# A change to a kernel

A Trainium2 kernel in raw Bass. Each change is traced through the code before it is run; then its result is given, and at the end why.

## The inputs

From the reference program:

~~~python
kernel_name = 'mk_prb_d1_jaxref_r8_fd708a'
_drawn_inputs = setup_inputs
def setup_inputs(seed: int=0):
    np.random.seed(seed)
    _w = jnp.asarray
    def _L0_attn_setup():
        import jax, jax.numpy as jnp
        import numpy as np
        N_HEADS = 16
        LOCAL_WINDOW = 64
        ROPE_BASE = 10000.0
        def _rotate_half(x):
            x1 = x[..., 0::2]
            x2 = x[..., 1::2]
            return jnp.stack((-x2, x1), axis=-1).reshape(x.shape)
        def _rope_cache(T, hd, dtype):
            half = hd // 2
            inv_freq = 1.0 / ROPE_BASE ** (jnp.arange(half, dtype=dtype) / half)
            t = jnp.arange(T, dtype=dtype)
            freqs = t[:, None] * inv_freq[None, :]
            cos = jnp.repeat(jnp.cos(freqs), 2, axis=-1)
            sin = jnp.repeat(jnp.sin(freqs), 2, axis=-1)
            return (cos, sin)
        key = jax.random.key(seed)
        k1, k2, k3, k4 = jax.random.split(key, 4)
        B, T, C = (2, 256, 128)
        x = jax.random.normal(k1, (B, T, C), dtype=jnp.float32)
        Wqkv = jax.random.normal(k2, (3 * C, C), dtype=jnp.float32) * 0.02
        Wproj = jax.random.normal(k3, (C, C), dtype=jnp.float32) * 0.02
        bproj = jax.random.normal(k4, (C,), dtype=jnp.float32) * 0.02
        return {'x': x, 'Wqkv': Wqkv, 'Wproj': Wproj, 'bproj': bproj}
    _L0_attn_in = _L0_attn_setup()
    def _L0_ffn_setup():
        import jax, jax.numpy as jnp
        import numpy as np
        NUM_EXPERTS = 8
        TOP_K = 2
        D = 128
        H = 4 * D
        B, S = (4, 256)
        key = jax.random.key(seed)
        ks = jax.random.split(key, 8)
        s = 0.02
        return {'x': jax.random.normal(ks[0], (B, S, D), dtype=jnp.float32), 'gate_w': jax.random.normal(ks[1], (NUM_EXPERTS, D), dtype=jnp.float32) * s, 'gate_b': jnp.zeros((NUM_EXPERTS,), dtype=jnp.float32), 'w1': jax.random.normal(ks[2], (NUM_EXPERTS, D, H), dtype=jnp.float32) * s, 'b1': jnp.zeros((NUM_EXPERTS, H), dtype=jnp.float32), 'w2': jax.random.normal(ks[3], (NUM_EXPERTS, H, D), dtype=jnp.float32) * s, 'b2': jnp.zeros((NUM_EXPERTS, D), dtype=jnp.float32)}
    _L0_ffn_in = _L0_ffn_setup()
    _d = {'L0_attn_x': _L0_attn_in['x'], 'L0_attn_Wqkv': _L0_attn_in['Wqkv'], 'L0_attn_Wproj': _L0_attn_in['Wproj'], 'L0_attn_bproj': _L0_attn_in['bproj'], 'L0_ffn_gate_w': _L0_ffn_in['gate_w'], 'L0_ffn_gate_b': _L0_ffn_in['gate_b'], 'L0_ffn_w1': _L0_ffn_in['w1'], 'L0_ffn_b1': _L0_ffn_in['b1'], 'L0_ffn_w2': _L0_ffn_in['w2'], 'L0_ffn_b2': _L0_ffn_in['b2']}
    _x0 = _d['L0_attn_x']
    _d['L0_attn_x'] = jax.random.normal(jax.random.fold_in(jax.random.key(seed), 1), (32, 256, 128), dtype=_x0.dtype)
    del _x0
    return _d
def setup_inputs(seed=0):
    import zlib
    import numpy as np
    out = dict(_drawn_inputs(seed))
    spreads = {'L0_ffn_gate_b': (0.0, 0.1), 'L0_ffn_b1': (0.0, 0.48), 'L0_ffn_b2': (0.0, 0.1)}
    factors = {'L0_attn_Wqkv': 6.39, 'L0_attn_Wproj': 6.27, 'L0_attn_bproj': 2.773}
    for name, (base, spread) in spreads.items():
        noise = np.random.default_rng([zlib.crc32(name.encode()), seed]).standard_normal(out[name].shape)
        drawn = base * np.exp(spread * noise) if base else spread * noise
        out[name] = jnp.asarray(drawn.astype(out[name].dtype))
    for name, factor in factors.items():
        out[name] = (out[name] * factor).astype(out[name].dtype)
    return out
~~~

## The kernel

This version passes the check below. Parts that the changes do not touch are left out, as marked.

~~~python
import concourse.bass as bass
from concourse import mybir
from contextlib import ExitStack
ENGINES = ("tensor", "vector", "scalar", "gpsimd", "sync")
class Queues:
    def __init__(self, sems):
        self.sems = sems
        self.count = {name: 0 for name in sems}
        self.lists = {e: [] for e in ENGINES}
        self.waited = {e: {} for e in ENGINES}
    def wait(self, eng, *marks):
        for mark in marks:
            if mark is None:
                continue
            name, value = mark
            if self.waited[eng].get(name, 0) < value:
                self.waited[eng][name] = value
                self.lists[eng].append(("wait", name, value))
    def put(self, eng, fn, *marks, inc=True):
        self.wait(eng, *marks)
        if not inc:
            self.lists[eng].append(("run", fn, None, 0))
            return None
        self.count[eng] += 1
        self.lists[eng].append(("run", fn, eng, 1))
        return (eng, self.count[eng])
    def dma(self, eng, sem, fn, *marks):
        self.wait(eng, *marks)
        self.count[sem] += 16
        self.lists[eng].append(("run", fn, sem, 16))
        return (sem, self.count[sem])
    def emit(self, name, eng):
        for what, *rest in self.lists[name]:
            if what == "wait":
                eng.wait_ge(self.sems[rest[0]], rest[1])
            else:
                fn, sem, n = rest
# ... lines 38 to 40 left out
def attention_moe_kernel(nc, x, wqkv, wproj, bproj, gate_w, gate_b, w1, b1, w2, b2, cf, cb, out):
# ... lines 42 to 44 left out
    ALU = mybir.AluOpType
    ACT = mybir.ActivationFunctionType
    AX = mybir.AxisListType
    P = 128
    NT = 64
    NB = 32
    NE = 8
    SL = 256
    NS = 64 + 7
    F = 512
    NEG = -3.0e38
    EPS = 1e-5
    SCALE = 8.0 ** -0.5
    NV = 6
    GRP = 8
    Dst = [nc.dram_tensor(f"stack_{i}", (2, 6, P, 256), bf16).ap() for i in range(3)]
    Xs = nc.dram_tensor("slots_x", (NS * SL, P), f32).ap()
    Ys = nc.dram_tensor("slots_y", (NS * SL, P), f32).ap()
    ctx = ExitStack()
    with ctx:
        def sb(name, shape, dt=f32):
            return ctx.enter_context(nc.sbuf_tensor(name, shape, dt))
        xr = sb("xr", [P, NT, P])
        xn = sb("xn", [P, NT, P])
        xnT = sb("xnT", [P, NT * P])
        wq_s = sb("wq_s", [P, 384])
        wp_s = sb("wp_s", [P, P])
        gw_s = sb("gw_s", [P, NE])
        bp_s = sb("bp_s", [P, P])
        gb_s = sb("gb_s", [P, NE])
        cf_s = sb("cf_s", [P, 128 + 1024 + 8 + NS])
        cb_s = sb("cb_s", [P, 7 * 128], bf16)
        identf = cf_s[:, 0:128]
# ... lines 78 to 81 left out
        identb = cb_s[:, 0:128]
# ... lines 83 to 86 left out
        bst = sb("bst", [P, 2, 6])
        mv = sb("mv", [P, NT, 2])
        nw = sb("nw", [P, 3, GRP])
        rs = sb("rs", [P, NT])
        ra = sb("ra", [P, 2, 256])
        rb = sb("rb", [P, 2, 256])
        rc = sb("rc", [P, 2, 256])
        sp = sb("sp", [P, 2, 2, 3, 256], bf16)
        r1 = sb("r1", [P, 2, 512])
        Qs = sb("Qs", [P, 3, 8 * 256], bf16)
        Ks = sb("Ks", [P, 3, 8 * 256], bf16)
        V = sb("V", [P, NV, 3, 16, 9])
        mx = sb("mx", [P, 2, 16])
        mr = sb("mr", [P, 2, 16])
        ms = sb("ms", [P, 2, 48], bf16)
        mT = sb("mT", [48, 2, P], bf16)
        PT = sb("PT", [P, 2, 1024])
# ... lines 104 to 107 left out
        w1b = sb("w1b", [P, 2, F])
        w2b = sb("w2b", [P, 2, F])
        b1b = sb("b1b", [P, 2, 4])
        b2b = sb("b2b", [P, 2, P])
        xs = sb("xs", [P, 3, 2, P])
        xsT = sb("xsT", [P, 2, SL])
        hb = sb("hb", [P, 2, 4, SL])
        yb = sb("yb", [P, 2, 2, P])
        G = sb("G", [P, NT * NE])
        t1, t2 = w1b[:, 0, :], w1b[:, 1, :]
        tot, inc_ = w2b[:, 0, :], w2b[:, 1, :]
        zer = hb[:, 0, :, :].rearrange("p a b -> p (a b)")
        oh1 = hb[:, 1, 0:2, :].rearrange("p a b -> p (a b)")
        oh2 = hb[:, 1, 2:4, :].rearrange("p a b -> p (a b)")
        Mb = sb("Mb", [P, NT * NE], bf16)
        m1 = sb("m1", [P, NT])
# ... lines 124 to 128 left out
        pos = sb("pos", [P, 2, NT], i32)
        c8 = sb("c8", [P, 6, NE])
        ones8 = sb("ones8", [P, NT])
        te = sb("te", [P, 2, NS])
# ... lines 133 to 136 left out
        ps = ctx.enter_context(nc.psum_tensor("ps", [P, 8, 512], f32))
        names = list(ENGINES[:4]) + ["d_c", "d_xr"] + [f"d_x{g}" for g in range(NT // GRP)] \
            + ["d_z", "d_sc0", "d_sc1"] \
            + [f"d_w{i}" for i in range(3)] + [f"d_r{i}" for i in range(3)] + [f"d_m{i}" for i in range(2)] \
            + [f"d_e{i}" for i in range(3)] + [f"d_ew{i}" for i in range(2)] + [f"d_ey{i}" for i in range(2)] \
            + [f"d_g{i}" for i in range(2)] + [f"d_o{i}" for i in range(2)]
        sems = {n: ctx.enter_context(nc.semaphore("s_" + n)) for n in names}
        Q = Queues(sems)
        block = ctx.enter_context(nc.Block())
        bank = {b: [] for b in range(8)}
        def mm(o, l, r, start=True, stop=True, marks=(), inc=False):
            return Q.put("tensor", lambda e: e.matmul(o, l, r, start=start, stop=stop, skip_group_check=True),
                         *marks, inc=inc)
        def tr(o, i, ident, marks=(), inc=False):
            return Q.put("tensor", lambda e: e.transpose(o, i, ident), *marks, inc=inc)
        def act(o, i, f, marks=(), **kw):
            return Q.put("scalar", lambda e: e.activation(o, i, f, **kw), *marks)
        def tt(eng, o, a, b, op, *marks):
            return Q.put(eng, lambda e: e.tensor_tensor(o, a, b, op), *marks)
        def ts(eng, o, a, s1, s2, op0, op1, *marks):
            return Q.put(eng, lambda e: e.tensor_scalar(o, a, s1, s2, op0, op1), *marks)
        def ts1(eng, o, a, s1, op0, *marks):
            return Q.put(eng, lambda e: e.tensor_scalar(o, a, s1, None, op0), *marks)
        def stt(eng, o, a, s, b, op0, op1, *marks):
            return Q.put(eng, lambda e: e.scalar_tensor_tensor(out=o, in0=a, scalar=s, in1=b, op0=op0, op1=op1),
                         *marks)
        def cp(eng, o, i, *marks):
            return Q.put(eng, lambda e: e.tensor_copy(o, i), *marks)
        d_c = None
# ... lines 166 to 173 left out
        d_b = Q.put("scalar", lambda e: e.activation(cb_s[:], cb_f, ACT.Copy), d_c)
        k0 = Q.put("vector", lambda e: e.memset(zer[:], 0.0))
        vset = Q.put("gpsimd", lambda e: e.memset(V[:].rearrange("p a b h d -> p (a b h) d")[:, :, 8:9], 1.0))
        bank[4] = [Q.put("vector", lambda e: e.memset(ps[:, 4, :], 0.0))]
# ... lines 178 to 180 left out
        d_z = None
        NZ = NS * SL // 1024
# ... lines 183 to 186 left out
        if rem:
            d_z = Q.dma("sync", "d_z", lambda e: e.dma_start(
                Xs[NZ * 1024:NS * SL, :].rearrange("(p j) c -> p (j c)", p=P), zer[:, 0:rem]), k0)
        xn_done, xr_done, xT_done = {}, {}, {}
        gate_done = None
        stat = {}
        for g in range(NT // GRP):
            us = range(g * GRP, (g + 1) * GRP)
            agg = None
            for u in us:
                a = Q.put("vector", lambda e, u=u: e.bn_stats(bst[:, u % 2, :], xr[:, u, :]),
                          d_x[g], stat.get(u - 2))
                agg = stat[u] = Q.put("vector", lambda e, u=u: e.bn_aggr(mv[:, u, :], bst[:, u % 2, :]), a)
            u0 = g * GRP
            var = mv[:, u0:u0 + GRP, 1]
            y, a_, b_ = nw[:, 0, :], nw[:, 1, :], rs[:, u0:u0 + GRP]
            k = ts1("vector", a_, var, EPS, ALU.add, agg)
            k = ts1("vector", y.bitcast(i32), a_.bitcast(i32), 1, ALU.logical_shift_right, k)
            k = ts("vector", b_.bitcast(i32), y.bitcast(i32), -1.0, float(0x5f3759df), ALU.mult, ALU.add, k)
            for it in range(4):
                k = tt("vector", y, b_, b_, ALU.mult, k)
                k = tt("vector", y, y, a_, ALU.mult, k)
                k = ts("vector", y, y, -0.5, 1.5, ALU.mult, ALU.add, k)
                k = tt("vector", b_, b_, y, ALU.mult, k)
            for u in us:
                eng = "vector" if u % 2 else "gpsimd"
                xn_done[u] = ts(eng, xn[:, u, :], xr[:, u, :], mv[:, u, 0:1], rs[:, u:u + 1],
                                ALU.subtract, ALU.mult, k)
            for u in us:
                xr_done[u] = tt("gpsimd", xr[:, u, :], xr[:, u, :], bp_s[:], ALU.add, xn_done[u], d_c)
            for q in range(GRP // 4):
                b = (g * (GRP // 4) + q) % 4
                for j in range(4):
                    u = u0 + 4 * q + j
                    k = tr(ps[:, b, j * P:(j + 1) * P], xn[:, u, :], identf, [xn_done[u], d_c, *bank[b]], inc=(j == 3))
                uu = u0 + 4 * q
                e = act(xnT[:, uu * P:(uu + 4) * P], ps[:, b, :], ACT.Copy, [k])
                bank[b] = [e]
                for j in range(4):
                    u = uu + j
                    xT_done[u] = e
                    gate_done = mm(ps[:, 4, u * NE:(u + 1) * NE], xnT[:, u * P:(u + 1) * P], gw_s[:],
                                   marks=[e, *bank[4]], inc=True)
        def b64(ap):
            return ap.unsqueeze(1).broadcast_to((P, NT, NE))
        def b8(ap):
            return ap.unsqueeze(2).broadcast_to((P, NT, NE))
        def v3(t):
            return t[:].rearrange("p (t e) -> p t e", e=NE)
        def route():
            nonlocal_bank = []
            k = Q.put("vector", lambda e: e.tensor_tensor(v3(G), ps[:, 4, :].rearrange("p (t e) -> p t e", e=NE),
                                                          b64(gb_s[:]), ALU.add), gate_done, d_c)
            bank[4] = [k]
            io = ts1("vector", c8[:, 5, :], iota8, -8.0, ALU.add)
            def pick(src, mtop, oh, k):
                k = Q.put("vector", lambda e: e.reduce_max(mtop[:], v3(src), AX.X), k)
                mk = k
                k = tt("vector", v3(t1), v3(src), b8(mtop[:]), ALU.is_equal, k)
# ... lines 246 to 283 left out
            for ex in range(1, NE - 1):
                k = stt("vector", te[:, ex % 2, :], starts, c8[:, 4, ex:ex + 1], te[:, (ex - 1) % 2, :],
                        ALU.is_ge, ALU.add, k)
            kte = cp("vector", tei[:], te[:, (NE - 2) % 2, :], k)
            return kpos, kp, kte
        kpos, kp, kte = route()
        nsc = [0, 0]
        def scatter(u, n):
            i = (2 * u + n) % 2
            nsc[i] += 1
            return Q.dma("gpsimd", f"d_sc{i}", lambda e: e.indirect_dma_start(
                out=Xs, out_offset=bass.IndirectOffsetOnAxis(ap=pos[:, n, u:u + 1], axis=0),
                in_=xn[:, u, :], in_offset=None), kpos, d_z, xn_done[u])
        rope_done, qk_done, split_done, stw, stk, vdone = {}, {}, {}, {}, {}, {}
        mT_done, mload, exp_done, pv_done, st_done, red_done, os_done = {}, {}, {}, {}, {}, {}, {}
        msp, mx_done, att_done, s_done, trq = {}, {}, {}, {}, {}
        rbd, r1d, mrd, rcp, ysd, yTd, ph = {}, {}, {}, {}, {}, {}, {}
        def qkv(u):
            b, t = divmod(u, 2)
            c0 = u * P
            k = mm(ps[:, 5, 0:384], xnT[:, c0:c0 + P], wq_s[:], marks=[xT_done[u], d_c, *bank[5]], inc=(t == 0))
            if t == 1:
                k = mm(ps[:, 5, 384:512], xnT[:, c0 - 64:c0 + 64], wq_s[:, 256:384], inc=True)
            s = u % 2
            qk = ps[:, 5, 0:256].rearrange("p (a i r h) -> p a i r h", a=2, i=4, r=2)
            a = tt("vector", ra[:, s, :], ps[:, 5, 0:256], cosT[:, t, :], ALU.mult, k, rope_done.get(u - 2))
            bo = rb[:, s, :].rearrange("p (a r h) -> p a r h", a=8, r=2)
            so = sinT[:, t, :].rearrange("p (a r h) -> p a r h", a=8, r=2)
            qs = ps[:, 5, 0:256].rearrange("p (a r h) -> p a r h", a=8, r=2)
            b0 = tt("vector", bo[:, :, 0, :], qs[:, :, 1, :], so[:, :, 0, :], ALU.mult)
            b1_ = tt("vector", bo[:, :, 1, :], qs[:, :, 0, :], so[:, :, 1, :], ALU.mult)
            vb = b % NV
            if t == 0:
                v = act(V[:, vb, 0, :, 0:8], ps[:, 5, 256:384].rearrange("p (h d) -> p h d", d=8), ACT.Copy,
                        [k, vset, pv_done.get((2 * (b - NV) + 1, 1)), b1_])
            else:
                v = act(V[:, vb, 1:3, :, 0:8], ps[:, 5, 256:512].rearrange("p (a h d) -> p a h d", a=2, d=8),
                        ACT.Copy, [k, vset, b1_])
            vdone[u] = v
            bank[5] = [b1_, v]
            rope_done[u] = tt("gpsimd", rc[:, s, :], ra[:, s, :], rb[:, s, :], ALU.add, b1_, trq.get(u - 2))
            rbd[u] = b1_
        def qkt(b):
            for t in range(2):
# ... lines 328 to 338 left out
            bank[6] = [r]
            rv = r1[:, s, :].rearrange("p (a t) -> p a t", a=2)
            mid = cp("gpsimd", sp[:, s, :, 1, :], rv, r, stw.get(b - 2))
            lo = tt("gpsimd", sp[:, s, :, 2, :], rv, sp[:, s, :, 1, :], ALU.subtract, mid)
            split_done[b] = lo
            D = Dst[b % 3]
# ... lines 345 to 351 left out
        def load(b):
            s = b % 3
            D = Dst[b % 3]
            for a, T in ((0, Qs), (1, Ks)):
                Dv = D[a].rearrange("s (d h) t -> (s d) (h t)", h=16)
                for g in range(2):
                    stk[b] = Q.dma("sync", f"d_r{s}", lambda e, g=g, T=T, Dv=Dv: e.dma_start(
                        T[64 * g:64 * g + 48, s, :], Dv[:, g * 2048:(g + 1) * 2048]),
                        stw[b], kset, st_done.get((2 * (b - 3) + 1, 1)))
        def scores(u, g):
# ... lines 362 to 368 left out
            for c in range(2):
                for h4 in range(4):
                    hh = 4 * c + h4
                    for blk in range(2):
                        j = 2 * t + blk
                        w0 = max(0, 64 * (j - 1))
                        k = mm(ps[64 * blk:64 * blk + 64, c, h4 * P:(h4 + 1) * P],
                               Qs[p0:p0 + 48, s, hh * 256 + 64 * j:hh * 256 + 64 * j + 64],
                               Ks[p0:p0 + 48, s, hh * 256 + w0:hh * 256 + w0 + P], False, True,
# ... lines 378 to 382 left out
            if g == 1:
                s2 = u % 2
                mv3 = ms[:, s2, :]
                h_ = cp("gpsimd", mv3[:, 0:16], mx[:, s2, :], m, mT_done.get(u - 2))
                r = tt("gpsimd", mr[:, s2, :], mx[:, s2, :], mv3[:, 0:16], ALU.subtract, h_, msp.get(u - 2))
                mrd[u] = r
                m_ = cp("gpsimd", mv3[:, 16:32], mr[:, s2, :], r)
                msp[u] = tt("gpsimd", mv3[:, 32:48], mr[:, s2, :], mv3[:, 16:32], ALU.subtract, m_)
        def shift(u):
            b, t = divmod(u, 2)
            s2 = u % 2
            pb = ps[0:48, 7, 0:64].bitcast(bf16)
            k = tr(pb, ms[:, s2, :], identb, [msp[u], *bank[7], d_b], inc=True)
            mT_done[u] = k
            c = act(mT[:, s2, :], pb, ACT.Copy, [k, mload.get(u - 2)])
            bank[7] = [c]
            for g in range(2):
                for part in range(3):
                    mload[u] = Q.dma("sync", f"d_m{s2}", lambda e, g=g, part=part: e.dma_start(
                        Qs[64 * g + 48 + part:64 * g + 49 + part, b % 3, :].rearrange(
                            "p (h t) -> p h t", h=8)[:, :, t * P:(t + 1) * P],
                        mT[16 * part + 8 * g:16 * part + 8 * g + 8, s2, :]),
                        c, st_done.get((2 * (b - 3) + 1, 1)))
        def scoresT(u, g):
            b, t = divmod(u, 2)
            s = b % 3
            p0 = 64 * g
            for c in range(2):
                o = ps[:, 2 + c, :].rearrange("p (h q) -> p h q", h=4)
                mm(o, identb, maskT[t].unsqueeze(1).broadcast_to((P, 4, P)), True, False,
                   [*bank[2 + c], mload[u], stk[b]])
            for c in range(2):
                for h4 in range(4):
                    hh = 4 * c + h4
                    wins = [(0, 0, P)] if t == 0 else [(64, 128, 64), (128, 192, 64)]
                    for w, q0, n in wins:
                        k = mm(ps[:, 2 + c, h4 * P + q0 - t * P:h4 * P + q0 - t * P + n],
                               Ks[p0:p0 + 51, s, hh * 256 + w:hh * 256 + w + P],
                               Qs[p0:p0 + 51, s, hh * 256 + q0:hh * 256 + q0 + n], False, True,
                               inc=(hh == 7 and (w, q0, n) == wins[-1]))
            st_done[(u, g)] = k
            i = (2 * u + g) % 2
            e = act(PT[:, i, :], ps[:, 2:4, :].rearrange("p c k -> p (c k)"), ACT.Exp,
                    [k, pv_done.get((u - 1, g))], scale=SCALE)
            bank[2] = bank[3] = [e]
            exp_done[(u, g)] = e
        def pv(u, g):
            b, t = divmod(u, 2)
            i = (2 * u + g) % 2
            vb = b % NV
            for hh in range(8):
                h = 8 * g + hh
                s_, j_ = divmod(h, 4)
                wins = [(0, 0, P)] if t == 0 else [(2, 0, 64), (1, 64, 64)]
                for w, q0, n in wins:
                    k = mm(ps[32 * j_:32 * j_ + 9, 4, s_ * P + q0:s_ * P + q0 + n],
                           V[:, vb, w, h, :], PT[:, i, hh * P + q0:hh * P + q0 + n],
                           marks=[exp_done[(u, g)], vdone[2 * b + t], *(bank[4] if g == 0 else [])],
                           inc=(hh == 7 and (w, q0, n) == wins[-1]))
            pv_done[(u, g)] = k
            if g == 1:
                os_done[u] = act(Os[:, u % 2, :], ps[:, 4, :], ACT.Copy, [k, rcp.get(u - 2)])
                bank[4] = [os_done[u]]
        def out_a(u):
            s = u % 2
            for j in range(4):
                k = tr(ps[:, 6, j * P:(j + 1) * P], Os[:, s, j * P:(j + 1) * P], identf, [os_done[u], *bank[6]],
                       inc=(j == 3))
            rcp[u] = k
            ov = ps[:, 6, :].rearrange("p (h d) -> p h d", d=32)
            r = Q.put("vector", lambda e: e.reciprocal(rd[:, s, :], ov[:, :, 8]), k, ysd.get(u - 2))
            ysd[u] = y = tt("vector", ys[:, s, :].rearrange("p (h d) -> p h d", d=8), ov[:, :, 0:8],
                            rd[:, s, :].unsqueeze(2).broadcast_to((P, 16, 8)), ALU.mult, r, yTd.get(u - 2))
            bank[6] = [y]
        def out_b(u):
            s = u % 2
            k = tr(ps[:, 7, 0:P], ys[:, s, :], identf, [ysd[u], *bank[7]], inc=True)
            yTd[u] = k
            c = act(yT[:, s, :], ps[:, 7, 0:P], ACT.Copy, [k, ph.get(u - 2)])
            bank[7] = [c]
        def out_c(u):
            s = u % 2
            c = bank[7]
            k = mm(ps[:, 7, 128:256], yT[:, s, :], wp_s[:], marks=[*c], inc=True)
            ph[u] = k
            att_done[u] = tt("vector", xr[:, u, :], ps[:, 7, 128:256], xr[:, u, :], ALU.add, k, xr_done[u])
            bank[7] = [att_done[u]]
        xsT_done, xs_ld, w_ld, gel, y_done, h_done, s1_done, s2_done, xt_pe = {}, {}, {}, {}, {}, {}, {}, {}, {}
        y_st = {}
        bankH = {"last": None}
        def eload(i, first):
            def loads(e):
                return e.dma_start(xs[:, i % 3, :, :], Xs[i * SL:(i + 1) * SL, :].rearrange("(s p) c -> p s c", p=P))
            xs_ld[i] = Q.dma("sync", f"d_e{i % 3}", loads, *first, xt_pe.get(i - 3))
        def wload(i):
            s = i % 2
            vals = {}
            def la(e):
                vals["e"] = e.value_load(tei[0:1, i:i + 1], min_val=0, max_val=NE - 1)
                return e.dma_start(w1b[:, s, :], w1[bass.ds(vals["e"], 1), :, :].rearrange("a p f -> p (a f)"))
            def lb(e):
                return e.dma_start(w2b[:, s, :], w2[bass.ds(vals["e"], 1), :, :].rearrange("a (p c) d -> p (a c d)", c=4))
            def lc(e):
                return e.dma_start(b1b[:, s, :], b1[bass.ds(vals["e"], 1), :].rearrange("a (p c) -> p (a c)", c=4))
            def ld(e):
                return e.dma_start(b2b[:, s, :], b2[bass.ds(vals["e"], 1), :].broadcast_to((P, P)))
            Q.dma("sync", f"d_ew{s}", la, kte, s1_done.get(i - 2))
            Q.dma("sync", f"d_ew{s}", lb, s2_done.get(i - 2))
            Q.dma("sync", f"d_ew{s}", lc, gel.get((i - 2, 3)))
            w_ld[i] = Q.dma("sync", f"d_ew{s}", ld, y_done.get(i - 2))
        def etr(i):
            s = i % 2
            bk = 6 + s
            for j in range(2):
                k = tr(ps[:, bk, j * P:(j + 1) * P], xs[:, i % 3, j, :], identf, [xs_ld[i], *bank[bk]], inc=(j == 1))
            xt_pe[i] = k
            xsT_done[i] = cp("vector", xsT[:, s, :], ps[:, bk, 0:SL], k, s1_done.get(i - 2))
            bank[bk] = [xsT_done[i]]
        def up(i):
            s = i % 2
            wv = w1b[:, s, :].rearrange("p (f c) -> p f c", c=4)
            for c in range(4):
                bk = 2 * s + c // 2
                o = ps[:, bk, (c % 2) * SL:(c % 2 + 1) * SL]
                k = mm(o, wv[:, :, c], xsT[:, s, :], marks=[w_ld[i], xsT_done[i], *(bank[bk] if c % 2 == 0 else [])],
                       inc=True)
                if c % 2 == 1:
                    for cc in (c - 1, c):
                        oo = ps[:, bk, (cc % 2) * SL:(cc % 2 + 1) * SL]
                        gel[(i, cc)] = act(hb[:, s, cc, :], oo, ACT.Gelu, [k, s2_done.get(i - 2)],
                                           bias=b1b[:, s, cc:cc + 1])
                    bank[bk] = [gel[(i, c)]]
            s1_done[i] = k
        def down(i):
            s = i % 2
            bk = 4 + s
            for j in range(2):
                for c in range(4):
                    k = mm(ps[:, bk, j * P:(j + 1) * P], hb[:, s, c, j * P:(j + 1) * P], w2b[:, s, c * P:(c + 1) * P],
                           c == 0, c == 3, marks=[gel[(i, 3)], *(bank[bk] if j == 0 and c == 0 else [])],
                           inc=(j == 1 and c == 3))
            s2_done[i] = k
            y_done[i] = tt("vector", yb[:, s, :, :], ps[:, bk, 0:SL].rearrange("p (j d) -> p j d", j=2),
                           b2b[:, s, :].unsqueeze(1).broadcast_to((P, 2, P)), ALU.add, k, y_st.get(i - 2))
            bank[bk] = [y_done[i]]
            y_st[i] = Q.dma("sync", f"d_ey{s}", lambda e: e.dma_start(
                Ys[i * SL:(i + 1) * SL, :].rearrange("(s p) c -> p s c", p=P), yb[:, s, :, :]), y_done[i])
        def experts(first):
            for i in range(min(2, NS)):
                eload(i, first)
                wload(i)
            etr(0)
            up(0)
            for i in range(NS):
                if i + 2 < NS:
                    eload(i + 2, first)
                if i + 1 < NS:
                    etr(i + 1)
                    up(i + 1)
                down(i)
                if i + 2 < NS:
                    wload(i + 2)
        comb, o_st, gat, o1d = {}, {}, {}, {}
        def combine(u):
            s = u % 2
            for n in range(2):
                gat[u] = Q.dma("gpsimd", f"d_g{s}", lambda e, n=n: e.indirect_dma_start(
                    out=g1[:, s, n, :], out_offset=None, in_=Ys,
                    in_offset=bass.IndirectOffsetOnAxis(ap=pos[:, n, u:u + 1], axis=0)),
                    y_st[NS - 1], y_st[NS - 2], comb.get(u - 2))
            k = stt("vector", o1[:, s, :], g1[:, s, 0, :], pw[:, 0, u:u + 1], xr[:, u, :], ALU.mult, ALU.add,
                    gat[u], att_done[u], kp, comb.get(u - 2))
            comb[u] = stt("vector", o2[:, s, :], g1[:, s, 1, :], pw[:, 1, u:u + 1], o1[:, s, :], ALU.mult, ALU.add,
                          k, o_st.get(u - 2))
            o_st[u] = Q.dma("sync", f"d_o{s}", lambda e: e.dma_start(out[u * P:(u + 1) * P, :], o2[:, s, :]), comb[u])
        def attention(b0, b1e, extra):
            u0, u1 = 2 * b0, 2 * b1e
            for n in range(u0 - 8, u1 + 2):
                def on(v):
                    return u0 <= v < u1
                if on(n + 2):
                    scores(n + 2, 0)
                if on(n):
                    scoresT(n, 0)
                if on(n - 1):
                    pv(n - 1, 1)
                if n % 2 == 0 and on(n + 6):
                    qkt((n + 6) // 2)
                if on(n + 8):
                    qkv(n + 8)
                if on(n + 2):
                    scores(n + 2, 1)
                if on(n - 1):
                    out_a(n - 1)
                if on(n):
                    scoresT(n, 1)
                    pv(n, 0)
                if on(n - 1):
                    out_b(n - 1)
                if on(n - 1):
                    out_c(n - 1)
                if on(n + 2):
                    shift(n + 2)
                if n % 2 == 0 and on(n + 4):
                    load((n + 4) // 2)
                extra(n)
        todo = [(u, n) for u in range(NT) for n in range(2)]
        last_sc = {}
        def do_scatter(n):
            for _ in range(4):
                if todo:
                    u, k = todo.pop(0)
                    last_sc[k] = scatter(u, k)
        SPLIT = 12
        attention(0, SPLIT, do_scatter)
        while todo:
            do_scatter(0)
        experts([last_sc[0], last_sc[1]])
        ready = list(range(NT))
        def do_combine(n):
            for _ in range(2):
                if ready and ready[0] in att_done and ready[0] < n - 1:
                    combine(ready.pop(0))
        attention(SPLIT, NB, do_combine)
        while ready:
            combine(ready.pop(0))
        Q.wait("sync", o_st[NT - 1], o_st[NT - 2])
        @block.sync
        def _(e):
            Q.emit("sync", e)
        @block.tensor
        def _(e):
            Q.emit("tensor", e)
        @block.vector
        def _(e):
            Q.emit("vector", e)
# ... lines 619 to 624 left out
def _constants():
# ... lines 626 to 632 left out
    C = np.repeat(cos[:, d // 2], 16, axis=1)
    S = np.repeat(sin[:, d // 2] * sign, 16, axis=1)
    C = np.concatenate([C, C], 1).reshape(2, 128, 256).transpose(1, 0, 2).reshape(128, 512)
    S = np.concatenate([S, S], 1).reshape(2, 128, 256).transpose(1, 0, 2).reshape(128, 512)
# ... lines 637 to 640 left out
    def allowed(q, k):
        return (k <= q) & (q - k <= 64)
    r = np.arange(128)
    mS, mT = [], []
# ... lines 645 to 653 left out
def kernel(**inputs):
# ... lines 655 to 669 left out
    args = [nc.dram_tensor(k, a.shape, _mybir.dt.from_np(a.dtype), kind="ExternalInput").ap()
            for k, a in arrays.items()]
    o = nc.dram_tensor("out_0", (8192, 128), _mybir.dt.float32, kind="ExternalOutput").ap()
# ... lines 673 to 676 left out
~~~

## The check

Each version is built for the chip and then run in the instruction-level simulator with its race detector on. The run must end, and the outputs must be finite and agree with the reference within bounds. A version can fail by a data race, a semaphore race, a deadlock, NaN or inf, wrong values, a read of memory that it has not written, or a refusal by the build. The simulator fills memory that was never written with NaN and refuses most reads of bytes that still belong to an earlier tile.

## Change 1, to the kernel above

~~~diff
--- before.py
+++ after.py
@@ -55,9 +55,12 @@
     NEG = -3.0e38
     EPS = 1e-5
     SCALE = 8.0 ** -0.5
+    CUT = 28
+    NW = 4
     NV = 6
     GRP = 8
     Dst = [nc.dram_tensor(f"stack_{i}", (2, 6, P, 256), bf16).ap() for i in range(3)]
+    Md = nc.dram_tensor("maxima", (2, 48, P), bf16).ap()
     Xs = nc.dram_tensor("slots_x", (NS * SL, P), f32).ap()
     Ys = nc.dram_tensor("slots_y", (NS * SL, P), f32).ap()
     ctx = ExitStack()
@@ -105,17 +108,17 @@
         rd = sb("rd", [P, 2, 16])
         ys = sb("ys", [P, 2, P])
         yT = sb("yT", [P, 2, P])
-        w1b = sb("w1b", [P, 2, F])
-        w2b = sb("w2b", [P, 2, F])
-        b1b = sb("b1b", [P, 2, 4])
-        b2b = sb("b2b", [P, 2, P])
-        xs = sb("xs", [P, 3, 2, P])
-        xsT = sb("xsT", [P, 2, SL])
+        wv_ = xn[:, 0:8 * NW, :].rearrange("p (n a b) c -> p n a (b c)", n=NW, a=2)
+        w1b, w2b = wv_[:, :, 0, :], wv_[:, :, 1, :]
+        b1b = sb("b1b", [P, NW, 4])
+        b2b = xn[:, 32:32 + NW, :]
+        tmp = sb("tmp", [P, 4, F])
+        xs = xn[:, 36:44, :].rearrange("p (n a) c -> p n a c", a=2)
+        xsT = xn[:, 44:50, :].rearrange("p (n a) c -> p n (a c)", a=2)
         hb = sb("hb", [P, 2, 4, SL])
-        yb = sb("yb", [P, 2, 2, P])
+        yb = xn[:, 50:54, :].rearrange("p (n a) c -> p n a c", a=2)
         G = sb("G", [P, NT * NE])
-        t1, t2 = w1b[:, 0, :], w1b[:, 1, :]
-        tot, inc_ = w2b[:, 0, :], w2b[:, 1, :]
+        t1, t2, tot, inc_ = (tmp[:, i, :] for i in range(4))
         zer = hb[:, 0, :, :].rearrange("p a b -> p (a b)")
         oh1 = hb[:, 1, 0:2, :].rearrange("p a b -> p (a b)")
         oh2 = hb[:, 1, 2:4, :].rearrange("p a b -> p (a b)")
@@ -138,7 +141,7 @@
         names = list(ENGINES[:4]) + ["d_c", "d_xr"] + [f"d_x{g}" for g in range(NT // GRP)] \
             + ["d_z", "d_sc0", "d_sc1"] \
             + [f"d_w{i}" for i in range(3)] + [f"d_r{i}" for i in range(3)] + [f"d_m{i}" for i in range(2)] \
-            + [f"d_e{i}" for i in range(3)] + [f"d_ew{i}" for i in range(2)] + [f"d_ey{i}" for i in range(2)] \
+            + [f"d_e{i}" for i in range(4)] + [f"d_ew{i}" for i in range(NW)] + [f"d_v{i}" for i in range(2)] + [f"d_ey{i}" for i in range(2)] \
             + [f"d_g{i}" for i in range(2)] + [f"d_o{i}" for i in range(2)]
         sems = {n: ctx.enter_context(nc.semaphore("s_" + n)) for n in names}
         Q = Queues(sems)
@@ -187,46 +190,45 @@
         if rem:
             d_z = Q.dma("sync", "d_z", lambda e: e.dma_start(
                 Xs[NZ * 1024:NS * SL, :].rearrange("(p j) c -> p (j c)", p=P), zer[:, 0:rem]), k0)
-        xn_done, xr_done, xT_done = {}, {}, {}
-        gate_done = None
-        stat = {}
-        for g in range(NT // GRP):
+        xn_done, xT_done, stat = {}, {}, {}
+        g_done = {}
+        def norm(g):
             us = range(g * GRP, (g + 1) * GRP)
-            agg = None
             for u in us:
                 a = Q.put("vector", lambda e, u=u: e.bn_stats(bst[:, u % 2, :], xr[:, u, :]),
                           d_x[g], stat.get(u - 2))
-                agg = stat[u] = Q.put("vector", lambda e, u=u: e.bn_aggr(mv[:, u, :], bst[:, u % 2, :]), a)
+                stat[u] = Q.put("vector", lambda e, u=u: e.bn_aggr(mv[:, u, :], bst[:, u % 2, :]), a)
             u0 = g * GRP
             var = mv[:, u0:u0 + GRP, 1]
             y, a_, b_ = nw[:, 0, :], nw[:, 1, :], rs[:, u0:u0 + GRP]
-            k = ts1("vector", a_, var, EPS, ALU.add, agg)
+            k = ts1("vector", a_, var, EPS, ALU.add, stat[u0 + GRP - 1])
             k = ts1("vector", y.bitcast(i32), a_.bitcast(i32), 1, ALU.logical_shift_right, k)
             k = ts("vector", b_.bitcast(i32), y.bitcast(i32), -1.0, float(0x5f3759df), ALU.mult, ALU.add, k)
-            for it in range(4):
+            for _ in range(3):
                 k = tt("vector", y, b_, b_, ALU.mult, k)
                 k = tt("vector", y, y, a_, ALU.mult, k)
                 k = ts("vector", y, y, -0.5, 1.5, ALU.mult, ALU.add, k)
                 k = tt("vector", b_, b_, y, ALU.mult, k)
             for u in us:
-                eng = "vector" if u % 2 else "gpsimd"
-                xn_done[u] = ts(eng, xn[:, u, :], xr[:, u, :], mv[:, u, 0:1], rs[:, u:u + 1],
+                xn_done[u] = ts("vector", xn[:, u, :], xr[:, u, :], mv[:, u, 0:1], rs[:, u:u + 1],
                                 ALU.subtract, ALU.mult, k)
-            for u in us:
-                xr_done[u] = tt("gpsimd", xr[:, u, :], xr[:, u, :], bp_s[:], ALU.add, xn_done[u], d_c)
+        def gates(g):
             for q in range(GRP // 4):
-                b = (g * (GRP // 4) + q) % 4
+                u0 = g * GRP + 4 * q
                 for j in range(4):
-                    u = u0 + 4 * q + j
-                    k = tr(ps[:, b, j * P:(j + 1) * P], xn[:, u, :], identf, [xn_done[u], d_c, *bank[b]], inc=(j == 3))
-                uu = u0 + 4 * q
-                e = act(xnT[:, uu * P:(uu + 4) * P], ps[:, b, :], ACT.Copy, [k])
-                bank[b] = [e]
+                    k = tr(ps[:, 7, j * P:(j + 1) * P], xn[:, u0 + j, :], identf,
+                           [xn_done[u0 + j], d_c, *bank[7]], inc=(j == 3))
+                e = act(xnT[:, u0 * P:(u0 + 4) * P], ps[:, 7, :], ACT.Copy, [k])
+                bank[7] = [e]
                 for j in range(4):
-                    u = uu + j
+                    u = u0 + j
                     xT_done[u] = e
-                    gate_done = mm(ps[:, 4, u * NE:(u + 1) * NE], xnT[:, u * P:(u + 1) * P], gw_s[:],
-                                   marks=[e, *bank[4]], inc=True)
+                    k = mm(ps[:, 5, (u % GRP) * NE:(u % GRP + 1) * NE], xnT[:, u * P:(u + 1) * P], gw_s[:],
+                           marks=[e, *bank[5]], inc=True)
+            gv = G[:, g * GRP * NE:(g + 1) * GRP * NE].rearrange("p (t e) -> p t e", e=NE)
+            g_done[g] = tt("vector", gv, ps[:, 5, 0:GRP * NE].rearrange("p (t e) -> p t e", e=NE),
+                           gb_s[:].unsqueeze(1).broadcast_to((P, GRP, NE)), ALU.add, k, d_c)
+            bank[5] = [g_done[g]]
         def b64(ap):
             return ap.unsqueeze(1).broadcast_to((P, NT, NE))
         def b8(ap):
@@ -234,10 +236,7 @@
         def v3(t):
             return t[:].rearrange("p (t e) -> p t e", e=NE)
         def route():
-            nonlocal_bank = []
-            k = Q.put("vector", lambda e: e.tensor_tensor(v3(G), ps[:, 4, :].rearrange("p (t e) -> p t e", e=NE),
-                                                          b64(gb_s[:]), ALU.add), gate_done, d_c)
-            bank[4] = [k]
+            k = g_done[NT // GRP - 1]
             io = ts1("vector", c8[:, 5, :], iota8, -8.0, ALU.add)
             def pick(src, mtop, oh, k):
                 k = Q.put("vector", lambda e: e.reduce_max(mtop[:], v3(src), AX.X), k)
@@ -286,15 +285,16 @@
                         ALU.is_ge, ALU.add, k)
             kte = cp("vector", tei[:], te[:, (NE - 2) % 2, :], k)
             return kpos, kp, kte
-        kpos, kp, kte = route()
+        routed = {}
         nsc = [0, 0]
         def scatter(u, n):
             i = (2 * u + n) % 2
             nsc[i] += 1
             return Q.dma("gpsimd", f"d_sc{i}", lambda e: e.indirect_dma_start(
                 out=Xs, out_offset=bass.IndirectOffsetOnAxis(ap=pos[:, n, u:u + 1], axis=0),
-                in_=xn[:, u, :], in_offset=None), kpos, d_z, xn_done[u])
+                in_=xn[:, u, :], in_offset=None), routed['pos'], d_z, xn_done[u])
         rope_done, qk_done, split_done, stw, stk, vdone = {}, {}, {}, {}, {}, {}
+        mst = {}
         mT_done, mload, exp_done, pv_done, st_done, red_done, os_done = {}, {}, {}, {}, {}, {}, {}
         msp, mx_done, att_done, s_done, trq = {}, {}, {}, {}, {}
         rbd, r1d, mrd, rcp, ysd, yTd, ph = {}, {}, {}, {}, {}, {}, {}
@@ -321,7 +321,7 @@
                         ACT.Copy, [k, vset, b1_])
             vdone[u] = v
             bank[5] = [b1_, v]
-            rope_done[u] = tt("gpsimd", rc[:, s, :], ra[:, s, :], rb[:, s, :], ALU.add, b1_, trq.get(u - 2))
+            rope_done[u] = tt("vector", rc[:, s, :], ra[:, s, :], rb[:, s, :], ALU.add, b1_, trq.get(u - 2))
             rbd[u] = b1_
         def qkt(b):
             for t in range(2):
@@ -338,7 +338,7 @@
                    split_done.get(b - 2))
             bank[6] = [r]
             rv = r1[:, s, :].rearrange("p (a t) -> p a t", a=2)
-            mid = cp("gpsimd", sp[:, s, :, 1, :], rv, r, stw.get(b - 2))
+            mid = act(sp[:, s, :, 1, :], rv, ACT.Copy, [r, stw.get(b - 2)])
             lo = tt("gpsimd", sp[:, s, :, 2, :], rv, sp[:, s, :, 1, :], ALU.subtract, mid)
             split_done[b] = lo
             D = Dst[b % 3]
@@ -369,6 +369,10 @@
             for c in range(2):
                 for h4 in range(4):
                     hh = 4 * c + h4
+                    if t == 0:
+                        k = mm(ps[:, c, h4 * P:(h4 + 1) * P], Qs[p0:p0 + 48, s, hh * 256:hh * 256 + P],
+                               Ks[p0:p0 + 48, s, hh * 256:hh * 256 + P], False, True, inc=(hh == 7))
+                        continue
                     for blk in range(2):
                         j = 2 * t + blk
                         w0 = max(0, 64 * (j - 1))
@@ -381,28 +385,30 @@
                 ALU.max, negate=True), k, mrd.get(u - 2))
             bank[0] = bank[1] = [m]
             if g == 1:
-                s2 = u % 2
-                mv3 = ms[:, s2, :]
-                h_ = cp("gpsimd", mv3[:, 0:16], mx[:, s2, :], m, mT_done.get(u - 2))
-                r = tt("gpsimd", mr[:, s2, :], mx[:, s2, :], mv3[:, 0:16], ALU.subtract, h_, msp.get(u - 2))
-                mrd[u] = r
-                m_ = cp("gpsimd", mv3[:, 16:32], mr[:, s2, :], r)
-                msp[u] = tt("gpsimd", mv3[:, 32:48], mr[:, s2, :], mv3[:, 16:32], ALU.subtract, m_)
+                red_done[u] = m
+        def msplit(u):
+            m = red_done[u]
+            s2 = u % 2
+            mv3 = ms[:, s2, :]
+            h_ = cp("vector", mv3[:, 0:16], mx[:, s2, :], m, mT_done.get(u - 2))
+            r = tt("vector", mr[:, s2, :], mx[:, s2, :], mv3[:, 0:16], ALU.subtract, h_, msp.get(u - 2))
+            mrd[u] = r
+            m_ = cp("vector", mv3[:, 16:32], mr[:, s2, :], r)
+            msp[u] = tt("vector", mv3[:, 32:48], mr[:, s2, :], mv3[:, 16:32], ALU.subtract, m_)
         def shift(u):
             b, t = divmod(u, 2)
             s2 = u % 2
-            pb = ps[0:48, 7, 0:64].bitcast(bf16)
-            k = tr(pb, ms[:, s2, :], identb, [msp[u], *bank[7], d_b], inc=True)
+            pb = ps[0:48, 5, 0:64].bitcast(bf16)
+            k = tr(pb, ms[:, s2, :], identb, [msp[u], *bank[5], d_b], inc=True)
             mT_done[u] = k
-            c = act(mT[:, s2, :], pb, ACT.Copy, [k, mload.get(u - 2)])
-            bank[7] = [c]
+            c = act(mT[:, s2, :], pb, ACT.Copy, [k, mst.get(u - 2)])
+            bank[5] = [c]
+            mst[u] = Q.dma("sync", f"d_v{s2}", lambda e: e.dma_start(Md[s2], mT[:, s2, :]), c, mload.get(u - 2))
             for g in range(2):
-                for part in range(3):
-                    mload[u] = Q.dma("sync", f"d_m{s2}", lambda e, g=g, part=part: e.dma_start(
-                        Qs[64 * g + 48 + part:64 * g + 49 + part, b % 3, :].rearrange(
-                            "p (h t) -> p h t", h=8)[:, :, t * P:(t + 1) * P],
-                        mT[16 * part + 8 * g:16 * part + 8 * g + 8, s2, :]),
-                        c, st_done.get((2 * (b - 3) + 1, 1)))
+                mload[u] = Q.dma("sync", f"d_m{s2}", lambda e, g=g: e.dma_start(
+                    Qs[64 * g + 48:64 * g + 51, b % 3, :].rearrange("p (h t) -> p h t", h=8)[:, :, t * P:(t + 1) * P],
+                    Md[s2].rearrange("(a h) t -> a h t", a=3)[:, 8 * g:8 * g + 8, :]),
+                    mst[u], st_done.get((2 * (b - 3) + 1, 1)))
         def scoresT(u, g):
             b, t = divmod(u, 2)
             s = b % 3
@@ -465,17 +471,17 @@
             c = bank[7]
             k = mm(ps[:, 7, 128:256], yT[:, s, :], wp_s[:], marks=[*c], inc=True)
             ph[u] = k
-            att_done[u] = tt("vector", xr[:, u, :], ps[:, 7, 128:256], xr[:, u, :], ALU.add, k, xr_done[u])
+            att_done[u] = tt("vector", xr[:, u, :], ps[:, 7, 128:256], xr[:, u, :], ALU.add, k)
             bank[7] = [att_done[u]]
         xsT_done, xs_ld, w_ld, gel, y_done, h_done, s1_done, s2_done, xt_pe = {}, {}, {}, {}, {}, {}, {}, {}, {}
-        y_st = {}
+        y_st, b_ld = {}, {}
         bankH = {"last": None}
         def eload(i, first):
             def loads(e):
-                return e.dma_start(xs[:, i % 3, :, :], Xs[i * SL:(i + 1) * SL, :].rearrange("(s p) c -> p s c", p=P))
-            xs_ld[i] = Q.dma("sync", f"d_e{i % 3}", loads, *first, xt_pe.get(i - 3))
-        def wload(i):
-            s = i % 2
+                return e.dma_start(xs[:, i % 4, :, :], Xs[i * SL:(i + 1) * SL, :].rearrange("(s p) c -> p s c", p=P))
+            xs_ld[i] = Q.dma("sync", f"d_e{i % 4}", loads, *first, xt_pe.get(i - 4))
+        def wload(i, first):
+            s = i % NW
             vals = {}
             def la(e):
                 vals["e"] = e.value_load(tei[0:1, i:i + 1], min_val=0, max_val=NE - 1)
@@ -486,62 +492,66 @@
                 return e.dma_start(b1b[:, s, :], b1[bass.ds(vals["e"], 1), :].rearrange("a (p c) -> p (a c)", c=4))
             def ld(e):
                 return e.dma_start(b2b[:, s, :], b2[bass.ds(vals["e"], 1), :].broadcast_to((P, P)))
-            Q.dma("sync", f"d_ew{s}", la, kte, s1_done.get(i - 2))
-            Q.dma("sync", f"d_ew{s}", lb, s2_done.get(i - 2))
-            Q.dma("sync", f"d_ew{s}", lc, gel.get((i - 2, 3)))
-            w_ld[i] = Q.dma("sync", f"d_ew{s}", ld, y_done.get(i - 2))
+            Q.dma("sync", f"d_ew{s}", la, routed['te'], *first, s1_done.get(i - NW))
+            Q.dma("sync", f"d_ew{s}", lb, s2_done.get(i - NW))
+            Q.dma("sync", f"d_ew{s}", lc, gel.get((i - NW, 3)))
+            w_ld[i] = Q.dma("sync", f"d_ew{s}", ld, y_done.get(i - NW))
+            b_ld[i] = tt("gpsimd", b2b[:, s, :], b2b[:, s, :], bp_s[:], ALU.add, w_ld[i], d_c)
         def etr(i):
             s = i % 2
             bk = 6 + s
             for j in range(2):
-                k = tr(ps[:, bk, j * P:(j + 1) * P], xs[:, i % 3, j, :], identf, [xs_ld[i], *bank[bk]], inc=(j == 1))
+                k = tr(ps[:, bk, j * P:(j + 1) * P], xs[:, i % 4, j, :], identf, [xs_ld[i], *bank[bk]], inc=(j == 1))
             xt_pe[i] = k
-            xsT_done[i] = cp("vector", xsT[:, s, :], ps[:, bk, 0:SL], k, s1_done.get(i - 2))
+            xsT_done[i] = cp("vector", xsT[:, i % 3, :], ps[:, bk, 0:SL], k, s1_done.get(i - 3))
             bank[bk] = [xsT_done[i]]
         def up(i):
             s = i % 2
-            wv = w1b[:, s, :].rearrange("p (f c) -> p f c", c=4)
+            sw = i % NW
+            wv = w1b[:, sw, :].rearrange("p (f c) -> p f c", c=4)
             for c in range(4):
                 bk = 2 * s + c // 2
                 o = ps[:, bk, (c % 2) * SL:(c % 2 + 1) * SL]
-                k = mm(o, wv[:, :, c], xsT[:, s, :], marks=[w_ld[i], xsT_done[i], *(bank[bk] if c % 2 == 0 else [])],
+                k = mm(o, wv[:, :, c], xsT[:, i % 3, :], marks=[w_ld[i], xsT_done[i], *(bank[bk] if c % 2 == 0 else [])],
                        inc=True)
                 if c % 2 == 1:
                     for cc in (c - 1, c):
                         oo = ps[:, bk, (cc % 2) * SL:(cc % 2 + 1) * SL]
                         gel[(i, cc)] = act(hb[:, s, cc, :], oo, ACT.Gelu, [k, s2_done.get(i - 2)],
-                                           bias=b1b[:, s, cc:cc + 1])
+                                           bias=b1b[:, sw, cc:cc + 1])
                     bank[bk] = [gel[(i, c)]]
             s1_done[i] = k
         def down(i):
             s = i % 2
             bk = 4 + s
+            sw = i % NW
             for j in range(2):
                 for c in range(4):
-                    k = mm(ps[:, bk, j * P:(j + 1) * P], hb[:, s, c, j * P:(j + 1) * P], w2b[:, s, c * P:(c + 1) * P],
+                    k = mm(ps[:, bk, j * P:(j + 1) * P], hb[:, s, c, j * P:(j + 1) * P], w2b[:, sw, c * P:(c + 1) * P],
                            c == 0, c == 3, marks=[gel[(i, 3)], *(bank[bk] if j == 0 and c == 0 else [])],
                            inc=(j == 1 and c == 3))
             s2_done[i] = k
             y_done[i] = tt("vector", yb[:, s, :, :], ps[:, bk, 0:SL].rearrange("p (j d) -> p j d", j=2),
-                           b2b[:, s, :].unsqueeze(1).broadcast_to((P, 2, P)), ALU.add, k, y_st.get(i - 2))
+                           b2b[:, sw, :].unsqueeze(1).broadcast_to((P, 2, P)), ALU.add, k, b_ld[i], y_st.get(i - 2))
             bank[bk] = [y_done[i]]
             y_st[i] = Q.dma("sync", f"d_ey{s}", lambda e: e.dma_start(
                 Ys[i * SL:(i + 1) * SL, :].rearrange("(s p) c -> p s c", p=P), yb[:, s, :, :]), y_done[i])
         def experts(first):
-            for i in range(min(2, NS)):
+            for i in range(3):
                 eload(i, first)
-                wload(i)
+                wload(i, first)
             etr(0)
+            etr(1)
             up(0)
             for i in range(NS):
+                if i + 3 < NS:
+                    eload(i + 3, first)
+                    wload(i + 3, first)
                 if i + 2 < NS:
-                    eload(i + 2, first)
+                    etr(i + 2)
                 if i + 1 < NS:
-                    etr(i + 1)
                     up(i + 1)
                 down(i)
-                if i + 2 < NS:
-                    wload(i + 2)
         comb, o_st, gat, o1d = {}, {}, {}, {}
         def combine(u):
             s = u % 2
@@ -551,59 +561,65 @@
                     in_offset=bass.IndirectOffsetOnAxis(ap=pos[:, n, u:u + 1], axis=0)),
                     y_st[NS - 1], y_st[NS - 2], comb.get(u - 2))
             k = stt("vector", o1[:, s, :], g1[:, s, 0, :], pw[:, 0, u:u + 1], xr[:, u, :], ALU.mult, ALU.add,
-                    gat[u], att_done[u], kp, comb.get(u - 2))
+                    gat[u], att_done[u], routed['weights'], comb.get(u - 2))
             comb[u] = stt("vector", o2[:, s, :], g1[:, s, 1, :], pw[:, 1, u:u + 1], o1[:, s, :], ALU.mult, ALU.add,
                           k, o_st.get(u - 2))
             o_st[u] = Q.dma("sync", f"d_o{s}", lambda e: e.dma_start(out[u * P:(u + 1) * P, :], o2[:, s, :]), comb[u])
-        def attention(b0, b1e, extra):
-            u0, u1 = 2 * b0, 2 * b1e
-            for n in range(u0 - 8, u1 + 2):
-                def on(v):
-                    return u0 <= v < u1
-                if on(n + 2):
-                    scores(n + 2, 0)
-                if on(n):
-                    scoresT(n, 0)
-                if on(n - 1):
-                    pv(n - 1, 1)
-                if n % 2 == 0 and on(n + 6):
-                    qkt((n + 6) // 2)
-                if on(n + 8):
-                    qkv(n + 8)
-                if on(n + 2):
-                    scores(n + 2, 1)
-                if on(n - 1):
-                    out_a(n - 1)
-                if on(n):
-                    scoresT(n, 1)
-                    pv(n, 0)
-                if on(n - 1):
-                    out_b(n - 1)
-                if on(n - 1):
-                    out_c(n - 1)
-                if on(n + 2):
-                    shift(n + 2)
-                if n % 2 == 0 and on(n + 4):
-                    load((n + 4) // 2)
-                extra(n)
+        def on(v):
+            return 0 <= v < NT
         todo = [(u, n) for u in range(NT) for n in range(2)]
+        ready = list(range(NT))
         last_sc = {}
-        def do_scatter(n):
-            for _ in range(4):
-                if todo:
-                    u, k = todo.pop(0)
-                    last_sc[k] = scatter(u, k)
-        SPLIT = 12
-        attention(0, SPLIT, do_scatter)
-        while todo:
-            do_scatter(0)
-        experts([last_sc[0], last_sc[1]])
-        ready = list(range(NT))
-        def do_combine(n):
-            for _ in range(2):
-                if ready and ready[0] in att_done and ready[0] < n - 1:
-                    combine(ready.pop(0))
-        attention(SPLIT, NB, do_combine)
+        norm(0)
+        norm(1)
+        gates(0)
+        for n in range(-8, NT + 2):
+            if on(n):
+                scoresT(n, 0)
+            if on(n - 1):
+                pv(n - 1, 1)
+            if on(n + 2):
+                scores(n + 2, 0)
+            if n % 2 == 0 and on(n + 6):
+                qkt((n + 6) // 2)
+            if on(n + 8):
+                qkv(n + 8)
+            if n % 2 == 0 and on(n + 4):
+                load((n + 4) // 2)
+            if on(n + 2):
+                scores(n + 2, 1)
+            if on(n - 1):
+                out_a(n - 1)
+            if on(n + 2):
+                msplit(n + 2)
+            if on(n):
+                scoresT(n, 1)
+            if on(n - 1):
+                out_b(n - 1)
+            if on(n):
+                pv(n, 0)
+            if on(n - 1):
+                out_c(n - 1)
+            if on(n + 2):
+                shift(n + 2)
+            if n + 10 < NT // GRP:
+                norm(n + 10)
+            if 1 <= n + 9 < NT // GRP:
+                gates(n + 9)
+            if n == 0:
+                routed["pos"], routed["weights"], routed["te"] = route()
+            if n > 0:
+                for _ in range(5):
+                    if todo:
+                        u, k = todo.pop(0)
+                        last_sc[k] = scatter(u, k)
+            if n == CUT:
+                assert not todo
+                experts([last_sc[0], last_sc[1]])
+            if n > CUT:
+                for _ in range(2):
+                    if ready and ready[0] < n - 1:
+                        combine(ready.pop(0))
         while ready:
             combine(ready.pop(0))
         Q.wait("sync", o_st[NT - 1], o_st[NT - 2])
~~~

### Trace

1. The hunks, in order.
 - Constants: `CUT = 28`, `NW = 4`, and a DRAM tensor `Md` (2, 48, 128) in bf16.
 - Buffers: `w1b`, `w2b`, `b2b`, `xs`, `xsT`, `yb` become views of `xn`. `tmp` holds `t1, t2, tot, inc_`, and `b1b` gets 4 slots.
 - Semaphores: `d_e` 4, `d_ew` 4, new `d_v` 2.
 - Normalization becomes `norm(g)` on vector with three Newton steps. `gates(g)` uses banks 7 and 5. `bp_s` leaves `xr`.
 - `route()` starts from `g_done[7]` and is called at n == 0.
 - Rope add and max split move to vector; `mid` moves to scalar.
 - `scores` issues one matmul per head when t == 0.
 - `shift` uses bank 5 and goes through `Md`.
 - Expert loads run three ahead. `b_ld` adds `bp_s` into `b2b`.
 - The two `attention` calls become one loop, with `experts` placed inside it at n == 28.

2. Views of `xn`. Weights take tiles 0–31 (4 slots × 2 × 4 tiles × 128 = 512 each, equal to `F`), `b2b` 32–35, `xs` 36–43, `xsT` 44–49 (3 × 256), `yb` 50–53. None overlap. Is any `xn` reader still active at the first write? `wload` and `eload` wait on `*first`, the last counts of `d_sc0` and `d_sc1`, which include every scatter. Scatters wait on `routed['pos']`, which descends from `g_done[7]` and so from all the gate transposes. `xsT` and `yb` are written downstream of `xs_ld`. That overlay is ordered. Scatters number 128 at five per n from n = 1, so `todo` empties at n = 26 and the assert holds.

3. Space per partition: about 16.4 KB of separate buffers go, and `tmp` adds 8192 bytes plus 32 for `b1b`. It shrinks.

4. `norm`. `nw` is reused by the next group. Its first write waits on `stat[u0 + GRP - 1]`, a later vector count than every earlier use, and VectorE is strict FIFO. Three Newton steps from the 0x5f3759df guess leave an error near fp32 rounding. `xr_done` disappears: `xr[:, u, :]` is now read by `norm` and updated by `att_done`, both on vector, and the latter waits on a PE count far downstream.

5. `gates`. Matmuls write bank 5 columns 0–63 behind `*bank[5]`; `g_done[g]` reads after the last of them and becomes `bank[5]`. The transposes use bank 7 behind its mark. At n = -8, `qkv(0)` finds `xT_done[0]` from `gates(0)`; at n = 0, `qkv(8)` needs `gates(1)`, emitted at n = -8. The last, `gates(7)`, comes at n = -2, before `route` at n = 0. The matmul lines inside `route` are left out, so their bank marks cannot be judged.

6. Bias move. `combine` adds pw0·y + pw1·y, each now carrying `bp_s`, which equals one `bp_s` if the two weights sum to 1. The weight lines are left out; nothing is concluded.

7. `shift` and `Md`. `mst[u]` waits on `c` and `mload[u-2]`; the loads wait on `mst[u]`; `mT` is rewritten only after `mst[u-2]`. Shapes: destination [3, 8, 128], source `Md[s2]` as [3, 8, 128]. For u = 2, slot 0 is overwritten only after `d_m0` reaches 32, both loads of u = 0. Sound.

8. `scores` at t == 0: the old blocks had j = 0 and 1, both with w0 = 0, hence keys 0–127. The merged matmul covers the same 128 × 128.
 Moved elementwise work: `lo` waits on `mid`, `msplit` on `red_done[u]`, and the slots on `mrd`, `msp`, `mT_done`. Those orders hold.

9. Expert pipeline. Trip i = 0: `wload(3)` fills slot 3, then `etr(2)`, `up(1)`, `down(0)`. Trip i = 1: `wload(4)` waits on `s1_done[0]`, `s2_done[0]`, `gel[(0, 3)]` and `y_done[0]`, all already emitted. Is `b_ld` protected? `y_done[i]` waits on it, and `ld` for i + 4 waits on `y_done[i]`. At i = 70 no further load is issued. `xsT` uses i % 3 with `s1_done.get(i - 3)`. No cycle appears.

10. Placement of `experts`. Before, it ran between two complete `attention` calls, with no tile halfway. Which PSUM contents are live at the end of trip n = 28? The trip issues `pv(27, 1)`, whose end sets `bank[4] = [os_done[27]]`, and later `pv(28, 0)`. `pv(28, 1)` comes only in trip 29.

11. `pv(28, 0)` handles h = 0–7, so `s_, j_ = divmod(h, 4)` gives s_ = 0, 1 and bank 4 columns 0–255. With g == 0 it updates no `bank[4]` mark and makes no copy. Those columns wait for `os_done[28]`, issued by `pv(28, 1)`.

12. `experts` then runs `down(0)`: s = 0, `bk = 4 + s` = 4, writing `ps[:, bk, j * P:(j + 1) * P]` for j = 0, 1, columns 0–255 on all 128 partitions. Its first matmul has start set, which overwrites. The mark it waits on is `os_done[27]`, already satisfiable. Every even i up to 70 repeats this.

13. In trip 29, `pv(28, 1)` writes h = 8–15, s_ = 2, 3, columns 256–511 only. Then `act(Os[:, u % 2, :], ps[:, 4, :], ...)` copies the whole bank. Columns 0–255 hold expert 70's down product rather than heads 0–7. `out_a` divides eight of these rows by another of them, so token tile 28 gets unrelated attention output for half its heads, before `wp_s`. TensorE matmuls start and complete in program order, so this occurs on every schedule, and the values are finite in general.

14. Is there also a race? `pv(28, 1)` has g == 1 and takes no `bank[4]` mark, while `y_done[70]` on vector reads bank 4 columns 0–255. PE waits on nothing from vector after `down(70)`. The PSUM notes of the Trainium skill say two engines on one bank and quadrant at once collide even at disjoint columns. Here the bytes are disjoint, and `scoresT(29, 0)` with two 512-column and sixteen 64-column matmuls stands between, so actual overlap is unlikely. It remains a possible earlier report.

15. Other banks at the cut: `scores(30, 1)` and `scoresT(28, 1)` have their reductions and exponentials recorded in banks 0–3; 5, 6 and 7 carry reader marks. Only bank 4 holds live partial output.

16. Weighing: the overwrite of heads 0–7 of tile 28 is certain; the bank 4 overlap is only possible. The forecast is finite but wrong output in rows 3584–3711, with a reported bank conflict as the alternative.

Verdict before the run: it gives wrong values (chance of passing: 4 in 100).

### Result

The version failed with a data race.

~~~text
PsumBankConflict: PSUM bank conflict (core 0): DVE READ(ps) and the earlier PE WRITE(ps) both use PSUM bank 4, partitions 0-31, and nothing orders them: the earlier instruction is PE instruction #3813 and engine DVE is only synchronized with PE instructions through #3794.
Prior Instruction I-7543 :  PE Matmult out=[dt.float32@ps_set+2304:[[4096, 9], [1, 128]]] in=[dt.float32@PT_set+1024:[[2048, 128], [1, 128]], dt.float32@V_set+936:[[2592, 128], [1, 9]]] start_tensor_calc=True stop_tensor_calc=True tile_size=(128, 32) tile_position=(0, 0) 
Current Instruction I-12740 : DVE TensorTensor wait:S[s_d_ey0]>=560 out=[dt.float32@xn_set+6400:[[8192, 128], [1, 256]]] in=[dt.float32@ps_set+2048:[[4096, 128], [1, 256]], dt.float32@xn_set+4352:[[8192, 128], [0, 2], [1, 128]]] op=AluOpType.add  update:S[s_vector]++1
~~~

## Trying a fix

Steps 14 and 10–13 found it: PE `ps_set+2304`, #3813, is `pv(28, 1)`; DVE `ps_set+2048`, I-12740 after `s_d_ey0` >= 560, is `y_done[70]`. `experts` can run outside a `pv` pair: after `pv(n - 1, 1)`, `os_done[28]` protects bank 4, curing race and overwrite.

~~~diff
--- before.py
+++ after.py
@@ -579,4 +579,7 @@
             if on(n - 1):
                 pv(n - 1, 1)
+            if n == CUT + 1:
+                assert not todo
+                experts([last_sc[0], last_sc[1]])
             if on(n + 2):
                 scores(n + 2, 0)
@@ -614,7 +617,4 @@
                         u, k = todo.pop(0)
                         last_sc[k] = scatter(u, k)
-            if n == CUT:
-                assert not todo
-                experts([last_sc[0], last_sc[1]])
             if n > CUT:
                 for _ in range(2):
~~~

`down(0)` now waits for `os_done[28]`, and `pv(29, 0)` waits for `y_done[70]`, so bank 4 is handed over whole both ways. `scoresT(29, 0)` is complete with its exponential recorded in banks 2 and 3, and every awaited mark is emitted earlier, so no deadlock appears. Remaining risks are the left-out bank marks of `scores` and the routing weights, which must sum to 1 for the bias move. A pass is likely. Chance of passing: 87 in 100.

The patched version passed the check.

The run confirms that moving `experts` behind `pv(28, 1)` removes the report and leaves the outputs within bounds; the patched version was not run on a chip. This cures the fault. Every part of the change is kept; `down(0)` now waits for the copy of tile 28. The forecast's risks rested on left-out lines of `scores` and `route`.

## Why change 1 failed

The deciding rule, from the message and the PSUM page of the Trainium skill, is that two engines on one bank and quadrant must be ordered even at disjoint columns. Before the change, `experts` stood between two complete `attention` calls, and the next writer, `pv(24, 0)`, took `bank[4]`. A chip would be harmed: the overwrite happens on every schedule, and an actual overlap would raise `PSUM_COLLISION` (not run).

The trace in hindsight. Step 14 had the exact pair, `pv(28, 1)` against `y_done[70]`, and noted that PE waits on nothing from vector after `down(70)`. It then called overlap "unlikely" because eighteen matmuls stand between, and step 16 ranked it as only possible.

That weighed elapsed time. The message shows that the race detector asks whether a wait orders the pair. The missing mark in `*(bank[4] if g == 0 else [])` is the same on every schedule, so the report was as certain as the overwrite. It also comes during the run, before outputs are compared.

Steps 10 to 13 are right on the code, but no run shows the wrong values, since the conflict was reported instead. The patched version has neither fault, because both came from running `experts` between the two halves of one tile's `pv`.

To carry over. When a phase is inserted into a software-pipelined loop, list the PSUM banks that hold half-finished output at the cut and the later writers that skip the bank mark. Count an unordered cross-engine pair on one bank and quadrant as a certain race report, however many instructions lie between.
